# A change to a kernel

A Trainium2 kernel in Tile for eight cores. Each change is traced through the code before it is run; then its result is given, and at the end why.

## The inputs

From the reference program:

~~~python
kernel_name = 'mk_adj_ffn_d2_adj_r2_410dcb'
~~~

The reference program's inputs, by name, type and shape, before any split over the cores:

~~~text
x: bfloat16 [4096, 128]
adj: bfloat16 [4096, 4096]
L0_gnn_kernel: bfloat16 [128, 128]
L0_gnn_bias: bfloat16 [128]
L0_gnn_beta: bfloat16 [4096]
L0_ffn_gamma: bfloat16 [128]
L0_ffn_beta: bfloat16 [128]
L0_ffn_Wr: bfloat16 [128, 8]
L0_ffn_br: bfloat16 [8]
L0_ffn_W1: bfloat16 [8, 128, 256]
L0_ffn_b1: bfloat16 [8, 256]
L0_ffn_W2: bfloat16 [8, 256, 128]
L0_ffn_b2: bfloat16 [8, 128]
L1_gnn_W: bfloat16 [128, 128]
L1_gnn_B: bfloat16 [128]
L1_ffn_Wg: bfloat16 [128, 8]
L1_ffn_bg: bfloat16 [8]
L1_ffn_bias: bfloat16 [8]
L1_ffn_W1: bfloat16 [8, 128, 256]
L1_ffn_b1: bfloat16 [8, 256]
L1_ffn_W2: bfloat16 [8, 256, 128]
L1_ffn_b2: bfloat16 [8, 128]
~~~

## The kernel

This version passes the check below.

~~~python
import math
import concourse.bass as bass
import concourse.tile as tile
from concourse import mybir
from concourse.masks import make_identity
AF = mybir.ActivationFunctionType
ALU = mybir.AluOpType
BF = mybir.dt.bfloat16
F32 = mybir.dt.float32
I16 = mybir.dt.int16
I32 = mybir.dt.int32
ET = mybir.EngineType
EPS = 1e-5
AXES = ("core_a", "core_b", "hbm")
def input_shard_spec():
    return {"adj": (AXES, None), "x": (AXES, None), "L0_gnn_beta": (AXES,)}
def kernel(tc, ins, outs):
    nc = tc.nc
    G = [list(range(8))]
    out = outs[0]
    E, D, H, T = 8, 128, 256, 4
    C_DE = math.sqrt(math.pi) / 2.0
    R2 = math.sqrt(2.0)
    YMIN = -15840
    TINY = 2.0 ** -100
    with (
        tc.tile_pool(name="big", bufs=1) as big,
        tc.tile_pool(name="wk", bufs=2) as wk,
        tc.tile_pool(name="sm", bufs=2) as sm,
        tc.tile_pool(name="ps", bufs=1, space=bass.MemoryType.PSUM) as ps,
        nc.allow_non_contiguous_dma(reason="small parameter loads"),
        tc.manual_schedule(engines={ET.Activation, ET.DVE, ET.PE, ET.Pool}),
    ):
        V, S, P, PE = nc.vector, nc.scalar, nc.gpsimd, nc.tensor
        adjT = big.tile([128, 8, 4, 512], BF, name="adjT")
        adjN = {}
        adjv = ins["adj"][:].rearrange("(a p) c -> p a c", p=128)
        x = ins["x"]
        xt = big.tile([128, 4, 128], BF, name="xt")
        xp = big.tile([128, 4, 128], BF, name="xp")
        def load_adj(eng, k):
            adjN[k] = wk.tile([128, 4, 512], BF, name="adjN", bufs=4)
            eng.dma_start(adjN[k][:], adjv[:, :, k * 512:(k + 1) * 512])
        nc.sync.dma_start(xt[:], x[:, :].rearrange("(t p) f -> p t f", p=128))
        load_adj(S, 0)
        S.preload_act_table_set("natural_log_exp_and_others")
        for k in range(1, 8):
            load_adj(nc.sync, k)
        P.dma_start(xp[:], x[:, :].rearrange("(p t) f -> p t f", t=4))
        Kb = big.tile([128, 128], BF, name="Kb")
        P.dma_start(Kb[:], ins["L0_gnn_kernel"][:, :])
        gbias = big.tile([128, 128], BF, name="gbias")
        P.dma_start(gbias[:], ins["L0_gnn_bias"][:].unsqueeze(0).to_broadcast([128, 128]))
        bown = big.tile([128, 4], BF, name="bown")
        P.dma_start(bown[:], ins["L0_gnn_beta"][:].rearrange("(t p) -> p t", p=128))
        gam = big.tile([128, 2], BF, name="gam")
        P.dma_start(gam[:, 0:1], ins["L0_ffn_gamma"][:].unsqueeze(1))
        P.dma_start(gam[:, 1:2], ins["L0_ffn_beta"][:].unsqueeze(1))
        cst = big.tile([128, 4], F32, name="cst")
        V.memset(cst[:, 2:3], math.e)
        V.memset(cst[:, 3:4], -R2)
        V.memset(cst[:, 0:1], EPS)
        V.memset(cst[:, 1:2], -0.5)
        ident = big.tile([128, 128], BF, name="ident")
        make_identity(nc, ident[:])
        M0 = big.tile([128, 128], BF, name="M0")
        P.affine_select(out=M0[:], in_=ident[:], pattern=[[0, 128]], compare_op=ALU.is_ge,
                        fill=-1.0, base=126, channel_multiplier=-1)
        P.memset(M0[:, 127:128], 0.0)
        e127 = big.tile([1, 128], BF, name="e127")
        P.memset(e127[:], 0.0)
        P.memset(e127[:, 127:128], 1.0)
        raw = {}
        Wmsg = big.tile([128, 128], BF, name="Wmsg")
        Bm = big.tile([128, 128], BF, name="Bm")
        def small_loads():
            for l, nm in ((0, "L0_ffn"), (1, "L1_ffn")):
                wr = big.tile([128, E], BF, name=f"wr_{l}")
                P.dma_start(wr[:], ins[nm + ("_Wr" if l == 0 else "_Wg")][:, :])
                b1 = big.tile([1, E * H], BF, name=f"b1_{l}")
                P.dma_start(b1[:], ins[nm + "_b1"][:].flatten().unsqueeze(0))
                br = big.tile([1, 2, E], BF, name=f"br_{l}")
                if l == 0:
                    P.dma_start(br[:, 0, :], ins[nm + "_br"][:].unsqueeze(0))
                else:
                    P.dma_start(br[:, 0, :], ins[nm + "_bg"][:].unsqueeze(0))
                    P.dma_start(br[:, 1, :], ins[nm + "_bias"][:].unsqueeze(0))
                b2 = big.tile([E, D], BF, name=f"b2_{l}")
                P.dma_start(b2[:], ins[nm + "_b2"][:, :])
                w1 = wk.tile([128, E, H], BF, name="w1", bufs=1)
                nc.sync.dma_start(w1[:], ins[nm + "_W1"][:].rearrange("e d h -> d e h"))
                w2 = big.tile([128, E, 2, D], BF, name=f"w2_{l}")
                nc.sync.dma_start(w2[:], ins[nm + "_W2"][:].rearrange("e (p k) d -> p e k d", k=2))
                raw[l] = (w1, wr, b1, br, w2, b2)
            nc.sync.dma_start(Wmsg[:], ins["L1_gnn_W"][:, :])
            nc.sync.dma_start(Bm[:], ins["L1_gnn_B"][:].unsqueeze(0).to_broadcast([128, 128]))
        misc = ps.tile([128, 512], F32, name="misc", tag="misc")
        pt_v = misc[:, 0:128].bitcast(BF).rearrange("p (t f) -> p t f", t=2)
        lg_v = misc[:, 128:144].rearrange("p (t f) -> p t f", t=2)
        fr_v = misc[:, 144:152]
        pb_v = misc[:, 256:512].rearrange("p (t f) -> p t f", t=2)
        POS = [0, 2, 3, 4, 5, 6, 1, 7]
        L = big.tile([128, 8, 4, 4, 128], BF, name="L")
        uP = [big.tile([128, 2, 4, 4, 128], F32, name=f"u{c}")[:] for c in range(2)]
        uP.append(adjT[:, 2:6].rearrange("p a b c -> p (a b c)").bitcast(F32)
                  .rearrange("p (u a t b) -> p u a t b", u=2, a=4, t=4))
        SRC = [POS[q // 4] * 4 + q % 4 for q in range(32)]
        def transp(k):
            tp = ps.tile([128, 4, 512], BF, name="tp", tag="h", bufs=2)
            for jt in range(4):
                for it in range(4):
                    PE.transpose(tp[:, jt, it * 128:(it + 1) * 128], adjN[k][:, it, jt * 128:(jt + 1) * 128], ident[:])
            V.tensor_scalar(adjT[:, k], tp[:], TINY, None, ALU.max)
        def w_ln(q):
            S.activation(L[:, q].rearrange("q j t p -> q j p t"),
                         adjT[:, POS[q]].rearrange("q j (p t) -> q j p t", t=4), AF.Ln)
            a = L[:, q].bitcast(I16)
            V.tensor_scalar(a, a, YMIN, None, ALU.min)
        def w_exp(q):
            S.activation(uP[q // 2][:, q % 2], L[:, q], AF.Exp, bias=0.0, scale=-1.0)
        def w_de(c, h):
            o = L[:, 2 * c:2 * c + 2, :, 2 * h:2 * h + 2, :].rearrange("q u j t p -> q (u j) t p")
            if c < 3:
                i = uP[c][:, :, :, 2 * h:2 * h + 2, :].rearrange("q u j t p -> q (u j) t p")
                S.activation(o, i, AF.Derivative_Erf, bias=cst[:, 3:4], scale=R2)
            else:
                S.activation(o, o, AF.Derivative_Erf, bias=0.0, scale=R2)
        def newton(q, t):
            r = adjT[:, POS[q]].rearrange("q j (p t) -> q t j p", t=4)[:, t]
            y0 = wk.tile([128, 4, 128], BF, name="n_y", bufs=2)
            a = wk.tile([128, 4, 128], F32, name="n_a", bufs=1)
            b = wk.tile([128, 4, 128], F32, name="n_b", bufs=1)
            o = L[:, q, :, t, :]
            P.tensor_scalar(y0[:].bitcast(I16), r.bitcast(I16), -1.0, 32498.0, ALU.mult, ALU.add)
            yield
            P.tensor_tensor(a[:], r, y0[:], ALU.mult)
            yield
            P.tensor_scalar(a[:], a[:], 1.0, -1.5, ALU.mult, ALU.add)
            yield
            P.tensor_tensor(b[:], a[:], a[:], ALU.mult)
            yield
            P.tensor_scalar(b[:], b[:], 1.0, 0.75, ALU.mult, ALU.add)
            yield
            P.tensor_tensor(a[:], b[:], y0[:], ALU.mult)
            yield
            P.tensor_scalar(o, a[:], -1.0, 1.0, ALU.mult, ALU.add)
            yield
        def newton_all(items):
            for q, t in items:
                yield from newton(q, t)
        def y_min(q, h):
            a = L[:, q, :, 2 * h:2 * h + 2, :].bitcast(I16)
            V.tensor_scalar(a, a, YMIN, None, ALU.min)
        nw = newton_all([(6, t) for t in range(4)] + [(7, t) for t in range(4)])
        def pool_steps(n):
            for _ in range(n):
                next(nw, None)
        xn = big.tile([128, 4, 128], BF, name="xn")
        st = sm.tile([128, 4, 6], F32, name="st")
        mv = sm.tile([128, 4, 2], F32, name="mv")
        rs0 = sm.tile([128, 4], F32, name="rs0")
        for t in range(4):
            V.bn_stats(st[:, t, :], xt[:, t, :])
        for t in range(4):
            V.bn_aggr(mv[:, t, :], st[:, t, :])
        S.activation(rs0[:], mv[:, :, 1], AF.Ln, bias=cst[:, 0:1], scale=1.0)
        S.activation(rs0[:], rs0[:], AF.Exp, bias=0.0, scale=-0.5)
        for t in range(4):
            V.tensor_scalar(xn[:, t, :], xt[:, t, :], mv[:, t, 0:1], rs0[:, t:t + 1], ALU.subtract, ALU.mult)
        V.memset(xn[:, :, 127:128], 1.0)
        xall = big.tile([128, 8, 4, 128], BF, name="xall")
        with tc.collective(replica_groups=G, shared_outs=[xall[:]], sems=1) as cc:
            n = cc.remote_dma_broadcast_einops(xall[:], xn[:], remote_sem=cc.sems[0], repeat="R p t f -> S p R t f")
            cc.wait_inc(cc.sems[0], n, acquire=[xall[:]])
        small_loads()
        transp(0)
        w_ln(0)
        transp(1)
        w_exp(0)
        Kf = big.tile([128, 129], BF, name="Kf")
        p = ps.tile([128, 128], F32, name="p_k", tag="y", bufs=2)
        PE.matmul(p[:], lhsT=M0[:], rhs=Kb[:], start=True, stop=True)
        V.tensor_copy(Kf[:, 0:128], p[:])
        V.tensor_copy(Kf[:, 128:129], ident[:, 127:128])
        dg = big.tile([128, 4, 128], BF, name="dg")
        for t in range(4):
            V.tensor_scalar(dg[:, t, :], ident[:], bown[:, t:t + 1], None, ALU.mult)
        xb = big.tile([128, 4, 128], F32, name="xb")
        P.tensor_tensor(xb[:], xp[:], gbias[:].unsqueeze(1).to_broadcast([128, 4, 128]), ALU.add)
        A0 = big.tile([128, 128], BF, name="A0")
        V.tensor_scalar(A0[:], M0[:], gam[:, 0:1], None, ALU.mult)
        V.tensor_copy(A0[:, 127:128], gam[:, 1:2])
        agg = ps.tile([128, 512], F32, name="agg", tag="acc")
        aggv = agg[:].rearrange("f (p t) -> f t p", t=4)
        def l0(k):
            for jt in range(4):
                j = 4 * k + jt
                PE.matmul(agg[:], lhsT=xall[:, k, jt, :], rhs=adjT[:, k, jt, :], start=(j == 0), stop=(j == 31),
                          skip_group_check=True)
        pool_steps(14)
        transp(2)
        w_ln(1)
        w_exp(1)
        transp(3)
        w_ln(2)
        w_exp(2)
        l0(0)
        for t in range(4):
            PE.matmul(agg[:, t * 128:(t + 1) * 128], lhsT=xn[:, t, :], rhs=dg[:, t, :], start=False, stop=False,
                      skip_group_check=True)
        transp(4)
        w_ln(3)
        w_exp(3)
        l0(1)
        transp(5)
        l0(2)
        transp(6)
        l0(3)
        transp(7)
        l0(4)
        l0(5)
        pool_steps(12)
        Wf, Wr2 = {}, {}
        def fold_r(l):
            w1, wr, b1, br, w2, b2 = raw[l]
            Wf[l] = big.tile([128, E, H], BF, name=f"W1f_{l}")
            Wr2[l] = big.tile([128, 2, E], BF, name=f"Wrf_{l}")
            A = A0 if l == 0 else M0
            p = fr_v
            PE.matmul(p, lhsT=A[:], rhs=wr[:], start=True, stop=False)
            if l == 1:
                PE.matmul(p, lhsT=e127[:], rhs=br[:, 1, :], start=False, stop=False)
            PE.matmul(p, lhsT=e127[:], rhs=br[:, 0, :], start=False, stop=True)
            V.tensor_copy(Wr2[l][:, 0, :], p)
            V.tensor_tensor(Wr2[l][:, 1, :], p, Wr2[l][:, 0, :], ALU.subtract)
        def fold_q(l, qs):
            w1, wr, b1, br, w2, b2 = raw[l]
            A = A0 if l == 0 else M0
            w1v = w1[:].rearrange("p e h -> p (e h)")
            W1v = Wf[l][:].rearrange("p e h -> p (e h)")
            for q in qs:
                p = ps.tile([128, 512], F32, name="p_fold", tag="y", bufs=2)
                PE.matmul(p[:], lhsT=A[:], rhs=w1v[:, q * 512:(q + 1) * 512], start=True, stop=False)
                PE.matmul(p[:], lhsT=e127[:], rhs=b1[:, q * 512:(q + 1) * 512], start=False, stop=True)
                V.tensor_copy(W1v[:, q * 512:(q + 1) * 512], p[:])
        fold_r(0)
        l0(6)
        fold_q(0, (0, 1))
        l0(7)
        aggs = big.tile([128, 4, 128], BF, name="aggs")
        V.tensor_copy(aggs[:], aggv)
        w_ln(4)
        w_exp(4)
        w_ln(5)
        w_exp(5)
        ko = ps.tile([128, 4, 256], F32, name="ko", tag="h", bufs=2)
        for t in range(4):
            PE.matmul(ko[:, t, 0:129], lhsT=aggs[:, t, :], rhs=Kf[:],
                      start=(t % 2 == 0), stop=(t % 2 == 1), skip_group_check=True)
        sc = big.tile([128, 4], F32, name="sc")
        V.reciprocal(sc[:], ko[:, :, 128])
        x1 = wk.tile([128, 4, 128], F32, name="x1", tag="xx", bufs=2)
        x2 = wk.tile([128, 4, 128], F32, name="x2", tag="xx", bufs=2)
        class LN:
            def __init__(self, lname, hf, double, ones_col):
                self.hf, self.double, self.n = hf, double, 127 if ones_col else 128
                self.s = sm.tile([128, 2, 6], F32, name="ln_s")
                self.mv = sm.tile([128, 2, 2], F32, name="ln_mv")
                self.rs = sm.tile([128, 2], F32, name="ln_rs")
                self.z = wk.tile([128, 2, 128], BF, name="z", bufs=4)
                if ones_col:
                    P.memset(self.z[:, :, 127:128], 1.0)
                self.lname = lname
            def stats(self, xin):
                self.x = xin
                for t in range(2):
                    V.bn_stats(self.s[:, t, :], xin[:, t, :])
                for t in range(2):
                    V.bn_aggr(self.mv[:, t, :], self.s[:, t, :])
                V.tensor_scalar(self.rs[:], self.mv[:, :, 1], (1.0 + EPS) if self.double else 1.0,
                                EPS * EPS if self.double else EPS, ALU.mult, ALU.add)
                P.tensor_tensor(self.rs[:], self.rs[:], cst[:, 1:2].to_broadcast([128, 2]), ALU.pow)
            def apply(self):
                n = self.n
                for t in range(2):
                    V.tensor_scalar(self.z[:, t, 0:n], self.x[:, t, 0:n], self.mv[:, t, 0:1], self.rs[:, t:t + 1],
                                    ALU.subtract, ALU.mult)
            def transpose(self, dst):
                p = pt_v
                for t in range(2):
                    PE.transpose(p[:, t, :], self.z[:, t, :], ident[:])
                V.tensor_copy(dst, p)
        class MoE:
            def __init__(self, l, hf, func):
                self.l, self.hf, self.func = l, hf, func
                self.zT = wk.tile([128, 2, 128], BF, name="zT", bufs=2)
                self.g = sm.tile([128, 2, 8], F32, name="g")
                self.acc = sm.tile([128, 2, 128], F32, name="macc")
                self.h, self.y = {}, {}
            def logits(self):
                self.lg = lg_v
                for t in range(2):
                    for k in range(2):
                        PE.matmul(self.lg[:, t, :], lhsT=self.zT[:, t, :], rhs=Wr2[self.l][:, k, :],
                                  start=(k == 0), stop=(k == 1), skip_group_check=True)
            def gate(self):
                def bc(a):
                    return a.unsqueeze(2).to_broadcast([128, 2, 8])
                srt = sm.tile([128, 2, 8], F32, name="srt")
                ls = sm.tile([128, 2, 8], F32, name="ls")
                th = sm.tile([128, 2], F32, name="th")
                wlo = sm.tile([128, 2], F32, name="wlo")
                g, g2 = self.g, sm.tile([128, 2, 8], F32, name="g2")
                self.gb = sm.tile([128, 2, 8], BF, name="gb")
                V.tensor_copy(ls[:], self.lg)
                for t in range(2):
                    V.max(srt[:, t, :], ls[:, t, :])
                V.tensor_tensor(g[:], ls[:], bc(srt[:, :, 0]), ALU.is_ge)
                V.tensor_tensor(g2[:], ls[:], bc(srt[:, :, 1]), ALU.is_ge)
                if self.l == 0:
                    V.tensor_tensor(th[:], srt[:, :, 0], srt[:, :, 1], ALU.subtract)
                    S.activation(th[:], th[:], AF.Tanh, bias=0.0, scale=0.5)
                    V.tensor_scalar(wlo[:], th[:], -0.5, 0.5, ALU.mult, ALU.add)
                else:
                    ex = sm.tile([128, 2], F32, name="ex")
                    V.tensor_tensor(ex[:], srt[:, :, 1], srt[:, :, 0], ALU.subtract)
                    P.tensor_tensor(ex[:], cst[:, 2:3].to_broadcast([128, 2]), ex[:], ALU.pow)
                    V.tensor_scalar(wlo[:], ex[:], 1.0, None, ALU.add)
                    V.reciprocal(wlo[:], wlo[:])
                    V.tensor_tensor(ex[:], ex[:], wlo[:], ALU.mult)
                    V.tensor_tensor(th[:], wlo[:], ex[:], ALU.subtract)
                    wlo = ex
                V.tensor_tensor(g[:], g[:], bc(th[:]), ALU.mult)
                V.tensor_tensor(g[:], g[:], bc(wlo[:]), ALU.add)
                V.tensor_tensor(g[:], g[:], g2[:], ALU.mult)
                V.tensor_copy(self.gb[:], g[:])
            def base_pe(self):
                gT = sm.tile([8, 2, 128], BF, name="gT")
                for t in range(2):
                    PE.transpose(pt_v[0:8][:, t, :], self.gb[:, t, :], ident[:])
                V.tensor_copy(gT[:], pt_v[0:8])
                for t in range(2):
                    PE.matmul(pb_v[:, t, :], lhsT=gT[:, t, :], rhs=raw[self.l][5][:], start=True, stop=True,
                              skip_group_check=True)
            def base_add(self):
                V.tensor_tensor(self.acc[:], pb_v, self.acc[:], ALU.add)
            def H(self, s):
                ph = self.h[s] = ps.tile([128, 2, 2, 256], F32, name="ph", tag="h", bufs=2)
                for e in range(2):
                    for k in range(2):
                        PE.matmul(ph[:, e, k, :], lhsT=Wf[self.l][:, 2 * s + e, k::2],
                                  rhs=self.zT[:].rearrange("f t p -> f (t p)"), start=True, stop=True,
                                  skip_group_check=True)
            def A(self, s):
                ph = self.h[s]
                self.h[s] = wk.tile([128, 2, 2, 256], BF, name="hT", bufs=3)
                S.activation(self.h[s][:], ph[:], self.func)
            def Y(self, s):
                py = self.y[s] = ps.tile([128, 2, 2, 128], F32, name="py", tag="y", bufs=2)
                for e in range(2):
                    for t in range(2):
                        for k in range(2):
                            PE.matmul(py[:, e, t, :], lhsT=self.h[s][:, e, k, t * 128:(t + 1) * 128],
                                      rhs=raw[self.l][4][:, 2 * s + e, k, :], start=(k == 0), stop=(k == 1),
                                      skip_group_check=True)
            def C(self, s, last=None):
                for e in range(2):
                    for t in range(2):
                        ee = 2 * s + e
                        o = last[:, t, :] if (ee == 7) else self.acc[:, t, :]
                        i = self.x[:, t, :] if (ee == 0) else self.acc[:, t, :]
                        V.scalar_tensor_tensor(o, self.y[s][:, e, t, :], self.g[:, t, ee:ee + 1], i,
                                               ALU.mult, ALU.add)
        ln = [LN("a", hf, True, True) for hf in range(2)]
        m = [MoE(0, hf, AF.Gelu) for hf in range(2)]
        for hf in range(2):
            for t in (2 * hf, 2 * hf + 1):
                V.scalar_tensor_tensor(x1[:, t, :], ko[:, t, 0:128], sc[:, t:t + 1], xb[:, t, :], ALU.mult, ALU.add)
            m[hf].x = x1[:, 2 * hf:2 * hf + 2, :]
            ln[hf].stats(m[hf].x)
            pool_steps(2)
        S.preload_act_table_set("gelu_and_others")
        ln[0].apply()
        ln[0].transpose(m[0].zT[:])
        m[0].logits()
        m[0].H(0)
        ln[1].apply()
        m[0].gate()
        m[0].A(0)
        m[0].H(1)
        ln[1].transpose(m[1].zT[:])
        m[0].A(1)
        fold_q(0, (2,))
        m[0].Y(0)
        m[0].H(2)
        m[0].C(0)
        fold_q(0, (3,))
        m[0].A(2)
        m[0].base_pe()
        m[0].Y(1)
        m[0].H(3)
        m[0].C(1)
        m[0].base_add()
        m[1].logits()
        m[0].A(3)
        m[0].Y(2)
        m[1].H(0)
        m[1].gate()
        m[0].C(2)
        m[1].A(0)
        m[0].Y(3)
        m[1].H(1)
        m[0].C(3, x2[:, 0:2, :])
        lnb = [LN("b", hf, False, False) for hf in range(2)]
        m[1].A(1)
        m[1].base_pe()
        m[1].Y(0)
        m[1].H(2)
        pool_steps(8)
        lnb[0].stats(x2[:, 0:2, :])
        m[1].C(0)
        lnb[0].apply()
        m[1].base_add()
        m[1].A(2)
        m[1].Y(1)
        m[1].H(3)
        m[1].C(1)
        z2T = big.tile([128, 4, 128], BF, name="z2T")
        z2v = z2T[:].rearrange("f a b -> f (a b)").rearrange("f (p t) -> f t p", t=4)
        lnb[0].transpose(z2v[:, 0:2, :])
        m[1].A(3)
        m[1].Y(2)
        m[1].C(2)
        m[1].Y(3)
        m[1].C(3, x2[:, 2:4, :])
        pool_steps(5)
        lnb[1].stats(x2[:, 2:4, :])
        Bc = big.tile([128, 128], F32, name="Bc")
        P.tensor_scalar(Bc[:], Bm[:], C_DE, 0.0, ALU.mult, ALU.add)
        lnb[1].apply()
        lnb[1].transpose(z2v[:, 2:4, :])
        for q in (6, 7):
            y_min(q, 0)
        pm = ps.tile([128, 4, 128], F32, name="pm", tag="y", bufs=2)
        for t in range(4):
            PE.matmul(pm[:, t, :], lhsT=z2T[:, t, :], rhs=Wmsg[:], start=True, stop=True, skip_group_check=True)
        msg = big.tile([128, 4, 128], BF, name="msg")
        V.scalar_tensor_tensor(msg[:], pm[:], C_DE, Bc[:].unsqueeze(1).to_broadcast([128, 4, 128]), ALU.mult, ALU.add)
        every = big.tile([128, 8, 4, 128], BF, name="every")
        with tc.collective(replica_groups=G, shared_outs=[every[:]], sems=1) as cc:
            n = cc.remote_dma_broadcast_einops(every[:], msg[:], remote_sem=cc.sems[0], repeat="R p t f -> S p R t f")
            cc.wait_inc(cc.sems[0], n, acquire=[every[:]])
        pool_steps(100)
        fold_r(1)
        fold_q(1, range(4))
        for q in (6, 7):
            y_min(q, 1)
        for c in range(4):
            w_de(c, 0)
        po = ps.tile([128, 4, 128], F32, name="po", tag="acc")
        def gnn(hf, cs):
            for q in [c * 8 + k for c in cs for k in range(8)]:
                for t in (2 * hf, 2 * hf + 1):
                    PE.matmul(po[:, t, :], lhsT=L[:, q // 4, q % 4, t, :],
                              rhs=every[:, SRC[q] // 4, SRC[q] % 4, :], start=(q == 0 and t == 2 * hf),
                              stop=(q == 31 and t == 2 * hf + 1), skip_group_check=True)
        x3 = wk.tile([128, 4, 128], F32, name="x3", tag="xx", bufs=2)
        ln = [LN("c", hf, False, True) for hf in range(2)]
        m = [MoE(1, hf, AF.Relu) for hf in range(2)]
        yo = [big.tile([128, 2, 128], BF, name=f"yo{h}") for h in range(2)]
        fin = [big.tile([128, 8, 2, 128], BF, name=f"fin{h}") for h in range(2)]
        def x3_ln(hf):
            r = slice(2 * hf, 2 * hf + 2)
            m[hf].x = x3[:, r, :]
            V.tensor_tensor(x3[:, r, :], po[:, r, :], x2[:, r, :], ALU.add)
            ln[hf].stats(x3[:, r, :])
            ln[hf].apply()
        gnn(0, range(4))
        x3_ln(0)
        w_de(0, 1)
        w_de(1, 1)
        gnn(1, (0,))
        ln[0].transpose(m[0].zT[:])
        m[0].logits()
        m[0].H(0)
        m[0].H(1)
        m[0].gate()
        w_de(2, 1)
        m[0].A(0)
        w_de(3, 1)
        m[0].A(1)
        gnn(1, (1, 2))
        m[0].Y(0)
        m[0].C(0)
        gnn(1, (3,))
        x3_ln(1)
        m[0].H(2)
        m[0].Y(1)
        m[0].base_pe()
        m[0].H(3)
        m[0].A(2)
        m[0].A(3)
        m[0].C(1)
        ln[1].transpose(m[1].zT[:])
        m[1].logits()
        m[1].H(0)
        m[0].Y(2)
        m[1].gate()
        m[0].base_add()
        m[0].C(2)
        m[0].Y(3)
        m[1].A(0)
        m[1].H(1)
        m[0].C(3, yo[0])
        m[1].A(1)
        m[1].Y(0)
        m[1].H(2)
        m[1].base_pe()
        m[1].C(0)
        m[1].base_add()
        m[1].A(2)
        m[1].Y(1)
        m[1].H(3)
        m[1].C(1)
        m[1].A(3)
        m[1].Y(2)
        m[1].C(2)
        m[1].Y(3)
        m[1].C(3, yo[1])
        with tc.collective(replica_groups=G, shared_outs=[f[:] for f in fin], sems=2) as cc:
            for h in range(2):
                n = cc.remote_dma_broadcast_einops(fin[h][:], yo[h][:], remote_sem=cc.sems[h],
                                                   repeat="R p t f -> S p R t f")
                cc.wait_inc(cc.sems[h], n, acquire=[fin[h][:]])
        ov = out[:].rearrange("(r p t) f -> p r t f", p=128, r=8)
        for h in range(2):
            (nc.sync, nc.scalar)[h].dma_start(ov[:, :, 2 * h:2 * h + 2, :], fin[h][:])
~~~

## The check

Each version is built for the chip and then run in the instruction-level simulator with its race detector on. The run must end, and the outputs must be finite and agree with the reference within bounds. A version can fail by a data race, a semaphore race, a deadlock, NaN or inf, wrong values, a read of memory that it has not written, or a refusal by the build. The simulator fills memory that was never written with NaN and refuses most reads of bytes that still belong to an earlier tile. Tile gives a tile its slot at its first write; tiles of one tag take their slots in the order in which the code first writes them, while other ready work may be reordered; a deadlock over slots is found when the kernel is built.

## Change 1, to the kernel above

~~~diff
--- before.py
+++ after.py
@@ -29,7 +29,7 @@
         tc.tile_pool(name="sm", bufs=2) as sm,
         tc.tile_pool(name="ps", bufs=1, space=bass.MemoryType.PSUM) as ps,
         nc.allow_non_contiguous_dma(reason="small parameter loads"),
-        tc.manual_schedule(engines={ET.Activation, ET.DVE, ET.PE, ET.Pool}),
+        tc.manual_schedule(engines={ET.Activation, ET.DVE, ET.PE, ET.Pool, ET.SP}),
     ):
         V, S, P, PE = nc.vector, nc.scalar, nc.gpsimd, nc.tensor
         adjT = big.tile([128, 8, 4, 512], BF, name="adjT")
@@ -47,6 +47,10 @@
         for k in range(1, 8):
             load_adj(nc.sync, k)
         P.dma_start(xp[:], x[:, :].rearrange("(p t) f -> p t f", t=4))
+        xn = big.tile([128, 4, 128], BF, name="xn")
+        xall = big.tile([128, 8, 4, 128], BF, name="xall")
+        xcc = tc.collective(replica_groups=G, shared_outs=[xall[:]], sems=1)
+        cc0 = xcc.__enter__()
         Kb = big.tile([128, 128], BF, name="Kb")
         P.dma_start(Kb[:], ins["L0_gnn_kernel"][:, :])
         gbias = big.tile([128, 128], BF, name="gbias")
@@ -76,17 +80,17 @@
         def small_loads():
             for l, nm in ((0, "L0_ffn"), (1, "L1_ffn")):
                 wr = big.tile([128, E], BF, name=f"wr_{l}")
-                P.dma_start(wr[:], ins[nm + ("_Wr" if l == 0 else "_Wg")][:, :])
+                nc.sync.dma_start(wr[:], ins[nm + ("_Wr" if l == 0 else "_Wg")][:, :])
                 b1 = big.tile([1, E * H], BF, name=f"b1_{l}")
-                P.dma_start(b1[:], ins[nm + "_b1"][:].flatten().unsqueeze(0))
+                nc.sync.dma_start(b1[:], ins[nm + "_b1"][:].flatten().unsqueeze(0))
                 br = big.tile([1, 2, E], BF, name=f"br_{l}")
                 if l == 0:
-                    P.dma_start(br[:, 0, :], ins[nm + "_br"][:].unsqueeze(0))
+                    nc.sync.dma_start(br[:, 0, :], ins[nm + "_br"][:].unsqueeze(0))
                 else:
-                    P.dma_start(br[:, 0, :], ins[nm + "_bg"][:].unsqueeze(0))
-                    P.dma_start(br[:, 1, :], ins[nm + "_bias"][:].unsqueeze(0))
+                    nc.sync.dma_start(br[:, 0, :], ins[nm + "_bg"][:].unsqueeze(0))
+                    nc.sync.dma_start(br[:, 1, :], ins[nm + "_bias"][:].unsqueeze(0))
                 b2 = big.tile([E, D], BF, name=f"b2_{l}")
-                P.dma_start(b2[:], ins[nm + "_b2"][:, :])
+                nc.sync.dma_start(b2[:], ins[nm + "_b2"][:, :])
                 w1 = wk.tile([128, E, H], BF, name="w1", bufs=1)
                 nc.sync.dma_start(w1[:], ins[nm + "_W1"][:].rearrange("e d h -> d e h"))
                 w2 = big.tile([128, E, 2, D], BF, name=f"w2_{l}")
@@ -99,10 +103,10 @@
         lg_v = misc[:, 128:144].rearrange("p (t f) -> p t f", t=2)
         fr_v = misc[:, 144:152]
         pb_v = misc[:, 256:512].rearrange("p (t f) -> p t f", t=2)
-        POS = [0, 2, 3, 4, 5, 6, 1, 7]
+        POS = [0, 1, 3, 4, 5, 6, 2, 7]
         L = big.tile([128, 8, 4, 4, 128], BF, name="L")
         uP = [big.tile([128, 2, 4, 4, 128], F32, name=f"u{c}")[:] for c in range(2)]
-        uP.append(adjT[:, 2:6].rearrange("p a b c -> p (a b c)").bitcast(F32)
+        uP.append(adjT[:, 3:7].rearrange("p a b c -> p (a b c)").bitcast(F32)
                   .rearrange("p (u a t b) -> p u a t b", u=2, a=4, t=4))
         SRC = [POS[q // 4] * 4 + q % 4 for q in range(32)]
         def transp(k):
@@ -114,6 +118,7 @@
         def w_ln(q):
             S.activation(L[:, q].rearrange("q j t p -> q j p t"),
                          adjT[:, POS[q]].rearrange("q j (p t) -> q j p t", t=4), AF.Ln)
+        def w_min(q):
             a = L[:, q].bitcast(I16)
             V.tensor_scalar(a, a, YMIN, None, ALU.min)
         def w_exp(q):
@@ -145,17 +150,26 @@
             yield
             P.tensor_scalar(o, a[:], -1.0, 1.0, ALU.mult, ALU.add)
             yield
+        def newton_dve(q, t):
+            r = adjT[:, POS[q]].rearrange("q j (p t) -> q t j p", t=4)[:, t]
+            y0 = wk.tile([128, 4, 128], BF, name="n_y2", bufs=1)
+            a = wk.tile([128, 4, 128], F32, name="n_a2", bufs=1)
+            b = wk.tile([128, 4, 128], F32, name="n_b2", bufs=1)
+            V.tensor_scalar(y0[:].bitcast(I16), r.bitcast(I16), -1.0, 32498.0, ALU.mult, ALU.add)
+            V.tensor_tensor(a[:], r, y0[:], ALU.mult)
+            V.scalar_tensor_tensor(b[:], a[:], -3.0, a[:], ALU.add, ALU.mult)
+            V.scalar_tensor_tensor(a[:], b[:], 3.0, y0[:], ALU.add, ALU.mult)
+            V.tensor_scalar(L[:, q, :, t, :], a[:], -1.0, 1.0, ALU.mult, ALU.add)
         def newton_all(items):
             for q, t in items:
                 yield from newton(q, t)
         def y_min(q, h):
             a = L[:, q, :, 2 * h:2 * h + 2, :].bitcast(I16)
             V.tensor_scalar(a, a, YMIN, None, ALU.min)
-        nw = newton_all([(6, t) for t in range(4)] + [(7, t) for t in range(4)])
+        nw = newton_all([(6, t) for t in range(4)] + [(7, t) for t in range(2)])
         def pool_steps(n):
             for _ in range(n):
                 next(nw, None)
-        xn = big.tile([128, 4, 128], BF, name="xn")
         st = sm.tile([128, 4, 6], F32, name="st")
         mv = sm.tile([128, 4, 2], F32, name="mv")
         rs0 = sm.tile([128, 4], F32, name="rs0")
@@ -168,58 +182,10 @@
         for t in range(4):
             V.tensor_scalar(xn[:, t, :], xt[:, t, :], mv[:, t, 0:1], rs0[:, t:t + 1], ALU.subtract, ALU.mult)
         V.memset(xn[:, :, 127:128], 1.0)
-        xall = big.tile([128, 8, 4, 128], BF, name="xall")
-        with tc.collective(replica_groups=G, shared_outs=[xall[:]], sems=1) as cc:
-            n = cc.remote_dma_broadcast_einops(xall[:], xn[:], remote_sem=cc.sems[0], repeat="R p t f -> S p R t f")
-            cc.wait_inc(cc.sems[0], n, acquire=[xall[:]])
+        n = cc0.remote_dma_broadcast_einops(xall[:], xn[:], remote_sem=cc0.sems[0], repeat="R p t f -> S p R t f")
+        cc0.wait_inc(cc0.sems[0], n, acquire=[xall[:]])
+        xcc.__exit__(None, None, None)
         small_loads()
-        transp(0)
-        w_ln(0)
-        transp(1)
-        w_exp(0)
-        Kf = big.tile([128, 129], BF, name="Kf")
-        p = ps.tile([128, 128], F32, name="p_k", tag="y", bufs=2)
-        PE.matmul(p[:], lhsT=M0[:], rhs=Kb[:], start=True, stop=True)
-        V.tensor_copy(Kf[:, 0:128], p[:])
-        V.tensor_copy(Kf[:, 128:129], ident[:, 127:128])
-        dg = big.tile([128, 4, 128], BF, name="dg")
-        for t in range(4):
-            V.tensor_scalar(dg[:, t, :], ident[:], bown[:, t:t + 1], None, ALU.mult)
-        xb = big.tile([128, 4, 128], F32, name="xb")
-        P.tensor_tensor(xb[:], xp[:], gbias[:].unsqueeze(1).to_broadcast([128, 4, 128]), ALU.add)
-        A0 = big.tile([128, 128], BF, name="A0")
-        V.tensor_scalar(A0[:], M0[:], gam[:, 0:1], None, ALU.mult)
-        V.tensor_copy(A0[:, 127:128], gam[:, 1:2])
-        agg = ps.tile([128, 512], F32, name="agg", tag="acc")
-        aggv = agg[:].rearrange("f (p t) -> f t p", t=4)
-        def l0(k):
-            for jt in range(4):
-                j = 4 * k + jt
-                PE.matmul(agg[:], lhsT=xall[:, k, jt, :], rhs=adjT[:, k, jt, :], start=(j == 0), stop=(j == 31),
-                          skip_group_check=True)
-        pool_steps(14)
-        transp(2)
-        w_ln(1)
-        w_exp(1)
-        transp(3)
-        w_ln(2)
-        w_exp(2)
-        l0(0)
-        for t in range(4):
-            PE.matmul(agg[:, t * 128:(t + 1) * 128], lhsT=xn[:, t, :], rhs=dg[:, t, :], start=False, stop=False,
-                      skip_group_check=True)
-        transp(4)
-        w_ln(3)
-        w_exp(3)
-        l0(1)
-        transp(5)
-        l0(2)
-        transp(6)
-        l0(3)
-        transp(7)
-        l0(4)
-        l0(5)
-        pool_steps(12)
         Wf, Wr2 = {}, {}
         def fold_r(l):
             w1, wr, b1, br, w2, b2 = raw[l]
@@ -243,15 +209,68 @@
                 PE.matmul(p[:], lhsT=A[:], rhs=w1v[:, q * 512:(q + 1) * 512], start=True, stop=False)
                 PE.matmul(p[:], lhsT=e127[:], rhs=b1[:, q * 512:(q + 1) * 512], start=False, stop=True)
                 V.tensor_copy(W1v[:, q * 512:(q + 1) * 512], p[:])
+        agg = ps.tile([128, 512], F32, name="agg", tag="acc")
+        aggv = agg[:].rearrange("f (p t) -> f t p", t=4)
+        def l0(k):
+            for jt in range(4):
+                j = 4 * k + jt
+                PE.matmul(agg[:], lhsT=xall[:, k, jt, :], rhs=adjT[:, k, jt, :], start=(j == 0), stop=(j == 31),
+                          skip_group_check=True)
+        transp(0)
+        w_ln(0)
+        transp(1)
+        w_ln(1)
+        w_min(0)
+        transp(2)
+        w_exp(0)
+        w_min(1)
+        transp(3)
+        w_ln(2)
+        w_exp(1)
+        pool_steps(8)
+        xb = big.tile([128, 4, 128], F32, name="xb")
+        P.tensor_tensor(xb[:], xp[:], gbias[:].unsqueeze(1).to_broadcast([128, 4, 128]), ALU.add)
+        Kf = big.tile([128, 129], BF, name="Kf")
+        p = ps.tile([128, 128], F32, name="p_k", tag="y", bufs=2)
+        PE.matmul(p[:], lhsT=M0[:], rhs=Kb[:], start=True, stop=True)
+        V.tensor_copy(Kf[:, 0:128], p[:])
+        V.tensor_copy(Kf[:, 128:129], ident[:, 127:128])
+        dg = big.tile([128, 4, 128], BF, name="dg")
+        for t in range(4):
+            V.tensor_scalar(dg[:, t, :], ident[:], bown[:, t:t + 1], None, ALU.mult)
+        A0 = big.tile([128, 128], BF, name="A0")
+        V.tensor_scalar(A0[:], M0[:], gam[:, 0:1], None, ALU.mult)
+        V.tensor_copy(A0[:, 127:128], gam[:, 1:2])
+        pool_steps(9)
+        l0(0)
+        for t in range(4):
+            PE.matmul(agg[:, t * 128:(t + 1) * 128], lhsT=xn[:, t, :], rhs=dg[:, t, :], start=False, stop=False,
+                      skip_group_check=True)
+        w_min(2)
+        transp(4)
+        w_ln(3)
+        w_exp(2)
+        l0(1)
+        w_min(3)
+        transp(5)
+        w_ln(4)
+        w_exp(3)
+        l0(2)
+        transp(6)
+        l0(3)
+        w_min(4)
+        transp(7)
+        w_ln(5)
+        w_exp(4)
+        l0(4)
+        l0(5)
         fold_r(0)
         l0(6)
         fold_q(0, (0, 1))
         l0(7)
         aggs = big.tile([128, 4, 128], BF, name="aggs")
         V.tensor_copy(aggs[:], aggv)
-        w_ln(4)
-        w_exp(4)
-        w_ln(5)
+        w_min(5)
         w_exp(5)
         ko = ps.tile([128, 4, 256], F32, name="ko", tag="h", bufs=2)
         for t in range(4):
@@ -378,7 +397,7 @@
                 V.scalar_tensor_tensor(x1[:, t, :], ko[:, t, 0:128], sc[:, t:t + 1], xb[:, t, :], ALU.mult, ALU.add)
             m[hf].x = x1[:, 2 * hf:2 * hf + 2, :]
             ln[hf].stats(m[hf].x)
-            pool_steps(2)
+            pool_steps(1)
         S.preload_act_table_set("gelu_and_others")
         ln[0].apply()
         ln[0].transpose(m[0].zT[:])
@@ -416,7 +435,7 @@
         m[1].base_pe()
         m[1].Y(0)
         m[1].H(2)
-        pool_steps(8)
+        pool_steps(10)
         lnb[0].stats(x2[:, 0:2, :])
         m[1].C(0)
         lnb[0].apply()
@@ -433,14 +452,12 @@
         m[1].C(2)
         m[1].Y(3)
         m[1].C(3, x2[:, 2:4, :])
-        pool_steps(5)
+        pool_steps(3)
         lnb[1].stats(x2[:, 2:4, :])
         Bc = big.tile([128, 128], F32, name="Bc")
         P.tensor_scalar(Bc[:], Bm[:], C_DE, 0.0, ALU.mult, ALU.add)
         lnb[1].apply()
         lnb[1].transpose(z2v[:, 2:4, :])
-        for q in (6, 7):
-            y_min(q, 0)
         pm = ps.tile([128, 4, 128], F32, name="pm", tag="y", bufs=2)
         for t in range(4):
             PE.matmul(pm[:, t, :], lhsT=z2T[:, t, :], rhs=Wmsg[:], start=True, stop=True, skip_group_check=True)
@@ -452,9 +469,14 @@
             cc.wait_inc(cc.sems[0], n, acquire=[every[:]])
         pool_steps(100)
         fold_r(1)
-        fold_q(1, range(4))
+        fold_q(1, (0, 1))
+        for q in (6, 7):
+            y_min(q, 0)
+        for t in (2, 3):
+            newton_dve(7, t)
         for q in (6, 7):
             y_min(q, 1)
+        fold_q(1, (2, 3))
         for c in range(4):
             w_de(c, 0)
         po = ps.tile([128, 4, 128], F32, name="po", tag="acc")
~~~

### Trace

1. Hunks in order.
 - `manual_schedule` gains `ET.SP`, so the sync queue now keeps code order.
 - `xn`, `xall` and the entry of the first collective move up, before the `Kb` load.
 - Seven small loads move from `P` to `nc.sync`.
 - `POS` becomes `[0, 1, 3, 4, 5, 6, 2, 7]`, and the third `uP` view becomes `adjT[:, 3:7]`.
 - `w_ln` loses its clamp, which becomes `w_min`.
 - `newton_dve` is added with three new tags (`n_y2`, `n_a2`, `n_b2`, `bufs=1`), and Pool's generator loses items (7,2) and (7,3).
 - The broadcast uses `cc0`, with explicit exit.
 - The `transp`/`w_ln`/`w_exp`/`l0` phase is reordered. `Kf`, `dg`, `A0` and `xb` move later, and the fold definitions move earlier.
 - The tail: `w_min(5)` and `w_exp(5)` follow `l0(7)`.
 - Several `pool_steps` counts change.
 - `y_min(q, 0)` moves after the second collective, `fold_q(1)` is split, and `newton_dve(7, t)` runs for t = 2, 3.

2. SP in code order. It issues `xt`, then `load_adj` 1 to 7. Tag `adjN` has 4 slots, so load 4 waits for the transposes of `adjN[0]`, and load 7 for those of `adjN[3]`. Can those transposes wait on something behind SP? `transp(0..3)` need `ident` and the `h` slots, with `V.tensor_scalar(adjT[:, k], tp[:], ...)` emptying each. They come before `l0(0)` on PE, so they do not need `xall`. Loads 4 to 7 proceed.

3. Further on SP, `w1` has `bufs=1`. The second `w1` DMA waits until `fold_q(0, (3,))` has read the first. Everything layer 0 needs (`wr_0`, `b1_0`, `br_0`, `b2_0`, `w1`, `w2_0`) stands ahead of it. Behind it stand `w2_1`, `Wmsg` and `Bm`, which are first used after layer 0. No cycle appears in the printed order.

4. The early collective. `xn` is written by `V.tensor_scalar` and the `V.memset` of column 127 before the broadcast reads it. `l0(0)` reads `xall` after `wait_inc(..., acquire=[xall[:]])`. What `__enter__` emits is not printed; nothing printed makes a Pool instruction between entry and broadcast wait on the broadcast.

5. `newton_dve` arithmetic. The Pool form computes b = (r·y − 1.5)² + 0.75 = r²y² − 3ry + 3, then 1 − b·y. The DVE form has a = ry, b = (a − 3)·a = a² − 3a, a = (b + 3)·y0, then 1 − a. The polynomial is identical. The operands are all SBUF on VectorE and legal. It reads slot `POS[7]` = 7, which the aliased `uP` view does not contain, so the source is intact at that late point. This closes.

6. Generator counts. Six items of seven steps make 42. Calls before the second collective are 8+9+1+1+10+3 = 32, and `pool_steps(100)` supplies the remaining 10. Item (7,1) is therefore complete before `y_min(7, 0)`, which moved after `pool_steps(100)`. `newton_dve` writes t = 2, 3 before `y_min(7, 1)`. All of `L[:, 7]` is written before `w_de(3, h)`.

7. Source permutation. `SRC` derives from `POS`: q block 6 maps to `every` slot 2 and block 1 to slot 1. This matches `w_ln(1)` reading slot 1 and Newton q = 6 reading slot 2. The order for q = 6 is sound too: `transp(2)` precedes `pool_steps(8)`.

8. The aliased view. One `adjT` slot is 4·512 = 2048 bf16 = 4096 bytes per partition. `adjT[:, 3:7]` is 8192 bf16 = 4096 fp32, viewed as [2, 4, 4, 128]. Index u = 0 is the first 2048 fp32 = 8192 bytes, hence slots 3 and 4. Index u = 1 is slots 5 and 6. `w_exp(q)` writes `uP[q // 2][:, q % 2]`, so `w_exp(4)` overwrites slots 3 and 4, and `w_exp(5)` slots 5 and 6.

9. Who still needs those slots? Does every reader precede the overwriter? The `w_ln` readers are `w_ln(2)` (slot 3), `w_ln(3)` (slot 4), `w_ln(4)` (slot 5) and `w_ln(5)` (slot 6). The first two stand before `w_exp(4)`, the last two before `w_exp(5)`. The matmul readers are `l0(k)`, through `rhs=adjT[:, k, jt, :]`. The order is `l0(2)`, `transp(6)`, `l0(3)`, `w_min(4)`, `transp(7)`, `w_ln(5)`, `w_exp(4)`, `l0(4)`, `l0(5)`, ..., `l0(6)`, `l0(7)`, `w_exp(5)`. `l0(3)` is before the write to slot 3. `w_exp(5)` is after `l0(5)` and `l0(6)`. But `l0(4)` stands after `w_exp(4)`, and slot 4 is in its output.

10. Could the framework run `l0(4)` before that write? It tracks dependencies by access history over one tensor in code order, so `l0(4)` becomes a reader of the data `w_exp(4)` wrote. PE therefore waits for ScalarE. This is ordered, so it is not a race, but PE reads fp32 reciprocals as bf16. In the version before, `w_exp(4)` followed `l0(7)`, so the conflict is new.

11. Is there a wait cycle? `w_exp(4)` waits for `l0(3)` and the clamp `w_min(4)`, both earlier, and `l0(4)` waits for `w_exp(4)`. All edges point forward in code order, so the build and run can continue.

12. What does `l0(4)` read? Slot 4 holds u[0] for j = 2, 3: 1024 fp32 per partition, seen as 2048 bf16. Every even bf16 is the low 16 mantissa bits of exp(−L), with L a bf16 logarithm. These bits are effectively arbitrary: any sign and any exponent. An exponent field of all ones, one pattern in 256, is inf or NaN; the next few fields are near 2^124 to 2^127. There are 128·1024 = 131072 such halves per core. L has limited distinct values, perhaps some hundreds if `adj` is continuous; the Gaussian of 1/adj − 1 suggests that. The draw itself is not printed.

13. The matmuls sum these with `xall` in fp32. Any inf or NaN pattern makes its whole output column non-finite, and repeated patterns near 2^127 can overflow the sum. `agg` then flows through `aggs`, `ko`, `V.reciprocal(sc[:], ...)`, `x1` and the layer norm into the outputs. If the drawn adjacency had only a handful of distinct values, the result could stay finite but wrong, because `sc` divides by an equally corrupted sum.

14. Remaining places. `w_min(q)` precedes `w_exp(q)` for q = 0 to 5. `Kf`, `dg` and `A0` are all written before their first use: `dg` before the diagonal matmuls, `A0` before `fold_r(0)`. The `y` tag order is `p_k`, then `p_fold`, each released by a copy. The new Newton tiles add 1024 + 2048 + 2048 = 5120 bytes per partition. The total was not formed in full here, and this remains a small risk of a build refusal.

15. Weighing. `l0(4)` reading slot 4 after `w_exp(4)` is certain on every schedule that respects the code's dependencies. The forecast is a run that ends with bad data: most likely NaN or inf from reinterpreted low mantissa halves, with finite wrong values as the alternative.

Verdict before the run: it produces NaN or inf (chance of passing: 3 in 100).

### Result

The version produced NaN or inf.

~~~text
concourse.bass_interp.WorkerFailure: Worker process crashed during simulation: 1 (exit code 1), 2 (exit code 1), 5 (exit code 1), 6 (exit code 1), 7 (exit code 1)
Worker 1 raised bass_rust.NonfiniteError: adjT_108 has 1 nan elements, 0.00152587890625%
(The other workers' errors are in this exception's `raised`, and on stderr.)
~~~

## Trying a fix

Steps 8 to 10 found it. Worker 1's `adjT_108` is `l0(4)`'s `rhs`: one NaN among 128·512 = 65536 elements is 0.00152587890625%, a low half of an fp32 value from `w_exp(4)`. That write must follow `l0(4)`, the last reader of slots 3 and 4.

~~~diff
--- before.py
+++ after.py
@@ -262,6 +262,6 @@
         transp(7)
         w_ln(5)
+        l0(4)
         w_exp(4)
-        l0(4)
         l0(5)
         fold_r(0)
~~~

After the swap, `l0(3)`, `l0(4)`, `w_ln(2)` and `w_ln(3)` all precede the write to slots 3 and 4, and `w_exp(5)` already follows `l0(7)`. ScalarE's wait for PE points backward in code, so no cycle or new tile arises. The remaining risk is a second fault hidden behind the NaN, in the early collective entry or the split Newton work; the recount of both finds none. Chance of passing: 90 in 100.

The patched version passed the check.

The pass confirms that the swap closes the fault, that no second fault stood behind it, and that the early collective entry and the split Newton work hold in the check; the patched version was not run on a chip. It cures the fault: `w_exp(4)` now waits for `l0(4)`. The rest of the change stays in place. Raising `l0(4)` above `transp(7)` would also do.

## Why change 1 failed

The rule, from the code, is that a buffer reused through a view of the same tensor needs every reader of its old contents ahead of the new writer, since a reader placed later in code order is made to wait for the new data. Earlier, `w_exp(4)` stood after `l0(7)`, which protected it.

On a chip (not run) the same order would feed these bits to the matmul, so the aggregate would be corrupt there too.

The trace in hindsight. The forecast before the run was right. Steps 8 to 10 decided it. Step 1 is false in "Seven small loads": six printed lines change queue, and they issue nine DMAs, four for layer 0 and five for layer 1.

Step 12 leaned on a guess about the draw, which is not printed. One pattern in 256 over the 32768 low halves of one operand would give about 128 non-finite values, far more than the single NaN reported. Step 13's path to the outputs was not needed, since the operand itself was caught.

The first result already settles step 14's space doubt, because the build reached simulation, and the patched version keeps those tiles. Its pass also bears out the absence of a cycle that steps 3 and 11 found, with `ET.SP` in code order, through the whole run.

To carry over. When a reorder moves a write into a buffer aliased by a bitcast view, convert the view to slots of the original buffer and check that every reader of the old contents of those slots, matmuls included, stands before the write.
